# A change to a kernel

A Trainium2 kernel in raw Bass. Each change is traced through the code before it is run; then its result is given, and at the end why.

## The inputs

From the reference program:

~~~python
kernel_name = 'mk_conv_seq_d1_conv_nchw384_r4_a9dfc2'
~~~

The reference program's inputs, by name, type and shape:

~~~text
x: float32 [32, 96, 56, 56]
L0_conv_g1: float32 [96]
L0_conv_b1: float32 [96]
L0_conv_w_qkv: float32 [96, 288]
L0_conv_b_qkv: float32 [288]
L0_conv_w_proj: float32 [96, 96]
L0_conv_b_proj: float32 [96]
L0_conv_g2: float32 [96]
L0_conv_b2: float32 [96]
L0_conv_w_fc1: float32 [96, 192]
L0_conv_b_fc1: float32 [192]
L0_conv_w_fc2: float32 [192, 96]
L0_conv_b_fc2: float32 [96]
~~~

## The kernel

This version passes the check below. Parts that the changes do not touch are left out, as marked.

~~~python
from contextlib import ExitStack
import numpy as np
import concourse.bass as bass
import concourse.mybir as mybir
F32 = mybir.dt.float32
F16 = mybir.dt.float16
ALU = mybir.AluOpType
ACT = mybir.ActivationFunctionType
AX = mybir.AxisListType
C, SIDE, WS, SHIFT, NH = 96, 56, 7, 3, 12
HD = C // NH
L = WS * WS
BANDS = SIDE // WS
PAIRS = BANDS // 2
TURNS = 4
TOK = BANDS * L
PT = 2 * L
PART = TOK // 2
W1 = 64
PR = W1 + L
QUADS = NH // 4
HID = 2 * C
REST = HID - 128
HEAD = 3 * HD
MASK0, MAXROW = C, C + 4
QUAD = C // QUADS
CH = 4 * L
GROUP = PAIRS * CH
EPS = 1e-5
SCALE = HD ** -0.5
GAIN = 64.0
FULL = 128
FILL = 96
LOAD, ORDER, TURN, BACK, QK, KEYS, VALUES, SCORE, STACK, PROB, WEIGH = 9, 7, 6, 5, 4, 3, 2, 2, 2, 0, -1
AFTER = 8
BIAS = -4
HIDDEN, RESULT, STORE = (-5, -4), (-6, -5), (-7, -6)
N_CONST = 9 + 6 + 4 + 6
class Band:
    def __init__(self, i, c):
        self.i, self.c = i, c
    def count(self, per, add=0):
        return per * self.c + add if self.i is None else self.i * (TURNS * BANDS * per) + (per * self.c + add)
    def used(self, ring, per):
        fixed = (self.c // ring + 1) * per
        return fixed if self.i is None else self.i * (TURNS * BANDS // ring * per) + fixed
    def image(self):
        return self.c // BANDS if self.i is None else self.i * TURNS + self.c // BANDS
    def step(self, d):
        return Band(self.i, self.c + d)
    def last(self):
        return self.c % BANDS == BANDS - 1
def build(nc, x, g1, b1, wqkv, bqkv, wproj, bproj, g2, b2, wfc1, bfc1, wfc2, bfc2,
          ident_d, heads_d, rows_d, out):
    images = x.shape[0]
    NB = images * BANDS
    FIRST = 9
    rounds = (NB - FIRST - LOAD) // (TURNS * BANDS)
    ctx = ExitStack()
    with ctx:
        def sb(name, shape, dt=F32):
            return ctx.enter_context(nc.sbuf_tensor(name, shape, dt))
        def sem(name):
            return ctx.enter_context(nc.semaphore(name))
        ident = sb("ident", [128, 128])
        half = sb("half", [128, 2 * PAIRS])
        wraw, w1raw = sb("wraw", [C, 3 * C]), sb("w1raw", [C, HID])
        wide, wide1 = sb("wide", [FULL, 3 * C]), sb("wide1", [FULL, HID])
# ... lines 69 to 71 left out
        wp, w2 = sb("wp", [FULL, C]), sb("w2", [FULL, 3, C])
        vec = sb("vec", [C, 6])
        G1, B1, BP, G2, B2, BF = range(6)
        xr = sb("xr", [C, 4, WS, SIDE])
        xw = sb("xw", [C, 8, TOK])
        tok, xn = sb("tok", [PT, 2, 2, PAIRS, C]), sb("xn", [PT, 2, 2 * PAIRS, C])
        st, mv = sb("st", [PT, 2, 2 * PAIRS, 6]), sb("mv", [PT, 2, 2 * PAIRS, 2])
        ve, rs = sb("ve", [PT, 2, 2 * PAIRS]), sb("rs", [PT, 2, 2 * PAIRS])
        xfh, xfl = sb("xfh", [FULL, 4, 2, TOK], F16), sb("xfl", [FULL, 4, 2, TOK], F16)
        nat = sb("nat", [C, 4, 4, TOK], F16)
        kst = sb("kst", [FULL, 3, QUADS, TOK], F16)
        qbd = sb("qbd", [FULL, 2, NH, TOK], F16)
        kbd = sb("kbd", [FULL, 2, NH, TOK], F16)
        qst = sb("qst", [FULL, 3, QUADS, TOK], F16)
# ... lines 86 to 88 left out
        probs = sb("probs", [FULL, 2, QUADS, PAIRS, CH])
        rsum = sb("rsum", [PR, 2, 2 * NH])
        on = sb("on", [PR, 2, 2, C])
        oT = sb("oT", [FULL, TOK])
# ... lines 93 to 95 left out
        psum = ctx.enter_context(nc.psum_tensor("psum", [128, 8, 512], F32))
        A, B, D, O_BANK, V_BANK, O_HALF = 0, 2, 6, 4, 5, 256
        side = C * 3 * TOK
        stack_pages = nc.dram_tensor("stack_pages", [4, 2 * (side + 3 * TOK)], F16, kind="Internal").ap()
        q_stack = [stack_pages[n, 0:side].rearrange("(c m t) -> c m t", m=3, t=TOK) for n in range(4)]
        k_stack = [stack_pages[n, TOK + side:TOK + 2 * side].rearrange("(c m t) -> c m t", m=3, t=TOK) for n in range(4)]
        both_parts = [stack_pages[n, TOK:TOK + 2 * side].rearrange("(s c m t) -> c s m t", s=2, m=3, t=TOK)[:, :, 0:2, :] for n in range(4)]
        high_parts = [stack_pages[n].rearrange("(s r) -> s r", s=2)[:, 0:side].rearrange("s (c m t) -> c s m t", m=3, t=TOK)[:, :, 0, :] for n in range(4)]
        consts_in, filled, rows_one, vbd_zero, vbd_ones = sem("consts_in"), sem("filled"), sem("rows_one"), sem("vbd_zero"), sem("vbd_ones")
        psum_clear, weights_wide, weights_high, weights_set = sem("psum_clear"), sem("weights_wide"), sem("weights_high"), sem("weights_set")
        bias_made, bias_set = sem("bias_made"), sem("bias_set")
        x_in = [sem(f"x_in{n}") for n in range(8)]
        nat_out = [sem(f"nat_out{n}") for n in range(4)]
        high_out = [sem(f"high_out{n}") for n in range(4)]
        key_in = [sem(f"key_in{n}") for n in range(2)]
        stack_in = [sem(f"stack_in{n}") for n in range(4)]
        max_in = [sem(f"max_in{n}") for n in range(2)]
        y_out = [sem(f"y_out{n}") for n in range(8)]
        STACK_IN, KEY_IN = 5 * 16, 5 * 16
        X_IN = [16] * 7 + [2 * 16]
        passed = sem("passed")
        x_ordered, t_made, tokens_in = sem("x_ordered"), sem("t_made"), sem("tokens_in")
        bn_done, stats_done, eps_done, root_done, centred, normed = (sem(n) for n in ("bn_done", "stats_done", "eps_done", "root_done", "centred", "normed"))
        n_made, n_high, n_low = sem("n_made"), sem("n_high"), sem("n_low")
# ... lines 120 to 128 left out
        def steps(engine, step):
            for t in range(-LOAD, FIRST):
                step(Band(None, t))
            with engine.Fori(0, rounds) as i:
                for t in range(TURNS * BANDS):
                    step(Band(i, FIRST + t))
            for t in range(FIRST + TURNS * BANDS * rounds, NB - STORE[1]):
                step(Band(None, t))
        def has(b):
            return b.i is not None or 0 <= b.c < NB
        def turns(b):
            return b.i is not None or 0 <= b.c < NB + AFTER
        def wait(engine, s, value):
            if not isinstance(value, int) or value > 0:
                engine.wait_ge(s, value)
        def alone(engine):
            engine.sem_inc(passed, 1)
        def masked_slot(b):
            return 2 if b.last() else b.c % 2
        def odd(t):
            return t.c % 2 == 1
        def image_rows(b):
            r = (b.c % BANDS) * WS + SHIFT
            return [(0, r, WS - SHIFT), (WS - SHIFT, 0, SHIFT)] if b.last() else [(0, r, WS)]
        def three_parts(bank):
            return psum[:, bank:bank + 2, :].rearrange("p b (s r) -> p (b s) r", s=2)[:, 0:3, 0:PART]
        @block.sync
        def _(sp):
            def const(dst, src):
                sp.dma_start(dst, src).then_inc(consts_in, 16)
            def column(n, v):
                const(vec[:, n:n + 1], v.rearrange("(c a) -> c a", a=1))
            sp.wait_ge(filled, 1)
            const(ident[:, :], ident_d)
            const(wraw[:, :], wqkv)
            const(w1raw[:, :], wfc1)
            const(wp[0:C, :], wproj)
            const(w2[:, 0, :], wfc2[0:FULL, :])
            for m in range(2):
                const(w2[REST * m:REST * (m + 1), 1 + m, :], wfc2[FULL:HID, :])
            const(brow[C:C + 1, :], bqkv.rearrange("(a c) -> a c", a=1))
            const(brow1[C:C + 1, :], bfc1.rearrange("(a c) -> a c", a=1))
            for n, v in ((G1, g1), (B1, b1), (BP, bproj), (G2, g2), (B2, b2), (BF, bfc2)):
                column(n, v)
            for n in range(2):
                const(kbd[QUAD:QUAD + 4, n, :, :], rows_d[2, 0:4])
                const(qbd[MASK0:MAXROW, n, :, :], rows_d[2, 0:4])
            for n in range(3):
                const(qst[QUAD:QUAD + 4, n, :, :], rows_d[n // 2, 0:4, 0:QUADS, :])
                const(kst[MASK0:MAXROW + 1, n, :, :], rows_d[n // 2, :, 0:QUADS, :])
            sp.wait_ge(consts_in, 16 * N_CONST)
            def load_x(b):
                wait(sp, x_ordered, b.count(1, -3))
                alone(sp)
                for at, row, rows in image_rows(b):
                    sp.dma_start(xr[:, b.c % 4, at:at + rows, :], x[b.image(), :, row:row + rows, :]).then_inc(x_in[b.c % 8], 16)
            def key_blocks(b):
                n = b.c % 2
                wait(sp, s_made, b.count(QUADS, -QUADS))
                alone(sp)
                sp.wait_ge(high_out[b.c % 4], b.used(4, 16))
                alone(sp)
                sp.dma_start(qst[0:QUAD, masked_slot(b), :, :], q_stack[b.c % 4].rearrange("(c a) m t -> m a c t", c=QUADS)[0]).then_inc(key_in[n], 16)
                for h in range(4):
                    sp.dma_start(kbd[HD * h:HD * (h + 1), n, h:NH:4, :],
                                 k_stack[b.c % 4].rearrange("(c h d) m t -> h m d c t", c=QUADS, h=4)[h, 2]).then_inc(key_in[n], 16)
            def stacks(b):
                n = b.c % 4
                wait(sp, p_made, b.count(QUADS, -QUADS))
                alone(sp)
                sp.wait_ge(nat_out[n], b.used(4, 16))
                alone(sp)
                sp.dma_start(kst[0:C, masked_slot(b), :, :], k_stack[n].rearrange("(c a) m t -> (a m) c t", c=QUADS)).then_inc(stack_in[n], 16)
                for h in range(4):
                    sp.dma_start(qbd[HEAD * h:HEAD * (h + 1), b.c % 2, h:NH:4, :],
                                 q_stack[n].rearrange("(c h d) m t -> h (d m) c t", c=QUADS, h=4)[h]).then_inc(stack_in[n], 16)
            def maxima(b):
                n = b.c % 2
                sp.wait_ge(max_row, b.count(1, 1))
                alone(sp)
                sp.dma_start(qbd[MAXROW:MAXROW + 1, n, :, :], mrow[:, n, :]).then_inc(max_in[n], 16)
            def save_parts(b):
                n = b.c % 4
                wait(sp, stack_in[n], b.step(-4).used(4, STACK_IN))
                alone(sp)
                sp.wait_ge(qk_high, b.count(1, 1))
                alone(sp)
                sp.dma_start(high_parts[n], nat[:, n, 0:4:2, :]).then_inc(high_out[n], 16)
                sp.wait_ge(qk_low, b.count(1, 1))
                alone(sp)
                sp.dma_start(both_parts[n], nat[:, n, :, :].rearrange("c (s m) t -> c s m t", s=2)).then_inc(nat_out[n], 16)
            def store_y(b):
                sp.wait_ge(y_made, b.count(1, 1))
                alone(sp)
                for at, row, rows in image_rows(b):
                    sp.dma_start(out[b.image(), :, row:row + rows, :], yr[:, b.c % 2, at:at + rows, :]).then_inc(y_out[b.c % 8], 16)
            def step(t):
                for offset, stage in ((LOAD, load_x), (KEYS, key_blocks)):
                    if has(t.step(offset)):
                        stage(t.step(offset))
                if odd(t):
                    for offset in STORE:
                        if has(t.step(offset)):
                            store_y(t.step(offset))
                for offset, stage in ((STACK, stacks), (SCORE, maxima), (QK, save_parts)):
                    if has(t.step(offset)):
                        stage(t.step(offset))
# ... lines 236 to 239 left out
        def _(pool):
            nc.gpsimd.memset(half[:, :], -0.5)
            nc.gpsimd.memset(vbd[:, :, :, :, :], 0.0).then_inc(vbd_zero, 1)
            pool.wait_ge(vbd_zero, 1)
            nc.gpsimd.memset(vbd[0:L, :, :, 0, HD:HD + 1], GAIN)
            nc.gpsimd.memset(vbd[W1:PR, :, :, 1, HD:HD + 1], GAIN).then_inc(vbd_ones, 1)
            pool.wait_ge(vbd_ones, 1)
            pool.wait_ge(consts_in, 16 * N_CONST)
            def order_x(b):
                pool.wait_ge(x_in[b.c % 8], b.used(8, X_IN[b.c % 8]))
                alone(pool)
                wait(pool, f_made, b.count(1, -7))
                alone(pool)
                src, dst, inner = xr[:, b.c % 4, :, :], xw[:, b.c % 8, :], BANDS - 1
                nc.gpsimd.tensor_copy(dst[:, 0:inner * L].rearrange("c (w r s) -> c w r s", w=inner, r=WS),
                                      src[:, :, SHIFT:SHIFT + inner * WS].rearrange("c r (w s) -> c w r s", s=WS))
                end = dst[:, inner * L:TOK].rearrange("c (r s) -> c r s", r=WS)
                nc.gpsimd.tensor_copy(end[:, :, 0:WS - SHIFT], src[:, :, SIDE - WS + SHIFT:SIDE])
                nc.gpsimd.tensor_copy(end[:, :, WS - SHIFT:WS], src[:, :, 0:SHIFT]).then_inc(x_ordered, 1)
            def add_bias(b):
                pool.wait_ge(t_made, b.step(AFTER).count(1, 1))
                alone(pool)
                nc.gpsimd.tensor_scalar(f[:, b.c % 8, :], f[:, b.c % 8, :], vec[:, BF:BF + 1], None, ALU.add).then_inc(f_biased, 1)
            def normalise(b):
                n = b.c % 2
                wide_by_token = [PT, 2 * PAIRS, C]
                pool.wait_ge(stats_done, b.count(1, 1))
                alone(pool)
                nc.gpsimd.tensor_scalar(ve[:, n, :], mv[:, n, :, 1], EPS, None, ALU.add).then_inc(eps_done, 1)
                wait(pool, n_made, b.count(1, -1))
                alone(pool)
                nc.gpsimd.tensor_tensor(xn[:, n, :, :], tok[:, n, :, :, :].rearrange("t k p c -> t (k p) c"), mv[:, n, :, 0:1].to_broadcast(wide_by_token),
                                        ALU.subtract).then_inc(centred, 1)
                pool.wait_ge(eps_done, b.count(1, 1))
                alone(pool)
                nc.gpsimd.tensor_tensor(rs[:, n, :], ve[:, n, :], half[0:PT, :], ALU.pow).then_inc(root_done, 1)
                pool.wait_ge(root_done, b.count(1, 1))
                alone(pool)
                pool.wait_ge(centred, b.count(1, 1))
                alone(pool)
                nc.gpsimd.tensor_tensor(xn[:, n, :, :], xn[:, n, :, :], rs[:, n, :].rearrange("t (g a) -> t g a", a=1).to_broadcast(wide_by_token),
                                        ALU.mult).then_inc(normed, 1)
            def step(t):
                if turns(t.step(TURN)):
                    normalise(t.step(TURN))
                if has(t.step(ORDER)):
                    order_x(t.step(ORDER))
                if has(t.step(BIAS)):
                    add_bias(t.step(BIAS))
            steps(pool, step)
        @block.tensor
        def _(pe):
            pe.wait_ge(consts_in, 16 * N_CONST)
            pe.wait_ge(psum_clear, 1)
            pe.wait_ge(rows_one, 1)
            nc.tensor.matmul(psum[C:C + 1, 1, 0:3 * C], vec[:, B1:B1 + 1], wraw[:, :], start=True, stop=True)
            nc.tensor.matmul(psum[C:C + 1, 2, 0:HID], vec[:, B2:B2 + 1], w1raw[:, :], start=True, stop=True).then_inc(bias_made, 1)
            pe.wait_ge(weights_set, 1)
            pe.wait_ge(vbd_ones, 1)
            def three(dst, high, low, b, kind):
                for n, (weights, tokens) in enumerate(((high, xfh), (high, xfl), (low, xfh))):
                    last = nc.tensor.matmul(dst, weights, tokens[:, b.c % 4, kind, :], start=n == 0, stop=n == 2)
                return last
            def most_and_rest(bank, high, low, b, kind):
                products = ((high, xfh), (high, xfl), (low, xfh))
                for n, (weights, tokens) in enumerate(products):
                    nc.tensor.matmul(three_parts(bank)[:, 0:2, :], weights[:, 0:FULL], tokens[:, b.c % 4, kind, :].rearrange("c (s t) -> c s t", s=2),
                                     start=n == 0, stop=n == 2)
                for n, (weights, tokens) in enumerate(products):
                    for s in range(2):
                        last = nc.tensor.matmul(psum[REST * s:REST * (s + 1), bank + 1, 0:PART], weights[:, FULL:FULL + REST], tokens[:, b.c % 4, kind, s * PART:(s + 1) * PART],
                                                start=n == 0, stop=n == 2)
                return last
            def values(t):
                b = t.step(VALUES)
                if not has(b):
                    return
                pe.wait_ge(n_low, b.count(1, 1))
                if has(t.step(WEIGH - 1)):
                    pe.wait_ge(f_made, t.step(WEIGH - 1).count(1, 1))
# ... lines 320 to 327 left out
                last.then_inc(v_made, 1)
            def scores(t, u):
                b = t.step(SCORE)
                if not has(b):
                    return
                if u == 0:
                    pe.wait_ge(key_in[b.c % 2], b.used(2, KEY_IN))
                    if odd(t):
                        if has(t.step(QK - 1)):
                            pe.wait_ge(qk_low, t.step(QK - 1).count(1, 1))
                    elif has(t.step(HIDDEN[1] - 1)):
                        pe.wait_ge(gelu_done, t.step(HIDDEN[1] - 1).count(1, 1))
                wait(pe, s_maxed, b.count(QUADS, u))
                for p in range(PAIRS):
                    for w in range(2):
# ... lines 343 to 345 left out
                last.then_inc(s_made, 1)
            def shifted(t, u):
                b = t.step(PROB)
                if not has(b):
                    return
                if u == 0:
                    pe.wait_ge(stack_in[b.c % 4], b.used(4, STACK_IN))
                    pe.wait_ge(max_in[b.c % 2], b.used(2, 16))
                    pe.wait_ge(n_low, t.step(BACK - 1).count(1, 1))
                wait(pe, exp_done, b.count(QUADS, u))
                for p in range(PAIRS):
                    for w in range(2):
                        toks = slice((2 * p + w) * L, (2 * p + w + 1) * L)
                        last = nc.tensor.matmul(psum[W1 * w:W1 * w + L, B + p // 2, p % 2 * CH:(p % 2 + 1) * CH],
                                                kst[:, masked_slot(b), u, toks], qbd[:, b.c % 2, 4 * u:4 * u + 4, toks], start=True, stop=True)
                last.then_inc(p_made, 1)
            def weighted(t, d):
                b = t.step(WEIGH)
                if not has(b):
                    return
                if d == 0:
                    pe.wait_ge(v_in, b.count(2, 2))
                    pe.wait_ge(exp_done, b.count(QUADS, QUADS))
                    wait(pe, o_in, b.count(2))
                for h in range(NH):
                    for n in range(2):
                        p = 2 * d + n
                        dst = psum[W1 * n:W1 * n + L, O_BANK, O_HALF * d:O_HALF * d + 2 * NH * (HD + 1)].rearrange("t (w h e) -> t w h e", w=2, h=NH)
# ... lines 374 to 376 left out
            def turn(t):
# ... lines 378 to 385 left out
                if odd(t):
                    if has(t.step(STORE[1])):
                        pe.wait_ge(y_made, t.step(STORE[1]).count(1, 1))
                    else:
                        wait(pe, tokens_in, b.count(1))
                else:
                    wait(pe, tokens_in, b.count(1))
                    if has(t.step(QK - 1)):
                        pe.wait_ge(qk_low, t.step(QK - 1).count(1, 1))
# ... lines 395 to 400 left out
            def back(t):
# ... lines 402 to 404 left out
                pe.wait_ge(normed, b.count(1, 1))
                if odd(t):
                    wait(pe, gelu_done, t.step(HIDDEN[1]).count(1, 1)) if has(t.step(HIDDEN[1])) else None
                if has(t.step(PROB)):
                    pe.wait_ge(exp_done, t.step(PROB).count(QUADS, QUADS))
                wait(pe, n_low, b.count(1))
                for kind in range(2):
                    for p in range(PAIRS):
                        last = nc.tensor.transpose(psum[0:C, B + kind, p * PT:(p + 1) * PT], xn[:, b.c % 2, kind * PAIRS + p, :], ident[0:PT, 0:PT])
                last.then_inc(n_made, 1)
            def queries_keys(t):
                b = t.step(QK)
                if not has(b):
                    return
                at = D if odd(t) else A
                pe.wait_ge(n_low, b.count(1, 1))
                if odd(t):
                    pe.wait_ge(tokens_in, t.step(TURN).count(1, 1))
                elif has(t.step(SCORE)):
                    pe.wait_ge(s_maxed, t.step(SCORE).count(QUADS, QUADS))
                for m in range(2):
                    last = three(psum[0:C, at + m, 0:TOK], wh[:, m * C:(m + 1) * C], wl[:, m * C:(m + 1) * C], b, 0)
                last.then_inc(qk_made, 1)
            def max_transpose(t):
                b = t.step(SCORE)
                if not has(b):
                    return
                pe.wait_ge(s_maxed, b.count(QUADS, QUADS))
                pe.wait_ge(v_in, t.step(VALUES).count(2, 2))
                alone(pe)
                nc.tensor.transpose(psum[0:NH * PAIRS, V_BANK, 0:PR], nmax[:, b.c % 2, :], ident[0:PR, 0:PR]).then_inc(mt_made, 1)
            def out_transposes(t):
                b = t.step(WEIGH)
                if not has(b):
                    return
                pe.wait_ge(o_normed, b.count(1, 1))
                alone(pe)
                for d in range(2):
                    for w in range(2):
                        n = 2 * d + w
                        last = nc.tensor.transpose(psum[0:C, O_BANK, n * 2 * W1:n * 2 * W1 + PR], on[:, d, w, :], ident[0:PR, 0:PR])
                last.then_inc(ot_made, 1)
            def project(t):
                b = t.step(WEIGH)
                if not has(b):
                    return
                pe.wait_ge(o_in, b.count(2, 2))
                if has(t.step(SCORE)):
                    pe.wait_ge(max_row, t.step(SCORE).count(1, 1))
                nc.tensor.matmul(psum[0:C, V_BANK, 0:TOK], wp[:, :], oT[:, :], start=True, stop=True).then_inc(proj_made, 1)
            def expand(t, n):
                b = t.step(HIDDEN[n])
                if not has(b):
                    return
                if n == 0:
                    pe.wait_ge(n_low, b.step(1 + AFTER).count(1, 1))
                    if has(t.step(PROB)):
                        pe.wait_ge(exp_done, t.step(PROB).count(QUADS, QUADS))
                elif has(t.step(SCORE)):
                    pe.wait_ge(s_maxed, t.step(SCORE).count(QUADS, QUADS))
                last = most_and_rest((B, A)[n], w1h, w1l, b, 1)
                last.then_inc(fc1_made, 1)
# ... lines 467 to 481 left out
            def step(t):
                if odd(t):
                    shifted(t, 0)
                    values(t)
                    scores(t, 0)
                    weighted(t, 0)
                    shifted(t, 1)
                    scores(t, 1)
                    weighted(t, 1)
                    shifted(t, 2)
                    scores(t, 2)
                    turn(t)
                    expand(t, 0)
                    expand(t, 1)
                    max_transpose(t)
                    out_transposes(t)
                    back(t)
                    queries_keys(t)
                    project(t)
                else:
                    scores(t, 0)
                    weighted(t, 0)
                    shifted(t, 0)
                    values(t)
                    scores(t, 1)
                    shifted(t, 1)
                    weighted(t, 1)
                    shifted(t, 2)
                    scores(t, 2)
                    turn(t)
                    out_transposes(t)
                    back(t)
                    max_transpose(t)
                    queries_keys(t)
                    project(t)
                    contract(t, 0)
                    contract(t, 1)
            steps(pe, step)
        @block.scalar
        def _(act):
            act.wait_ge(weights_set, 1)
            act.wait_ge(vbd_ones, 1)
            def value_blocks(t):
                b = t.step(VALUES)
                act.wait_ge(v_made, b.count(1, 1))
                for w in range(2):
                    rows = slice(W1 * w, W1 * w + L)
                    nc.scalar.activation(vbd[rows, b.c % 4, :, w, 0:HD], psum[rows, V_BANK, 0:PAIRS * C].rearrange("t (h d) -> t h d", d=HD),
                                         ACT.Copy).then_inc(v_in, 1)
            def exps(t, u):
                b = t.step(PROB)
                act.wait_ge(p_made, b.count(QUADS, u + 1))
                nc.scalar.activation(probs[0:PR, b.c % 2, u, :, :].rearrange("j (g q) k -> j g (q k)", g=2), psum[0:PR, B:B + 2, 0:2 * CH],
                                     ACT.Exp).then_inc(exp_done, 1)
            def by_token(t):
                b = t.step(TURN)
                act.wait_ge(t_made, b.count(1, 1))
                wait(act, normed, b.count(1, -1))
                nc.scalar.activation(tok[:, b.c % 2, :, :, :].rearrange("t k p c -> t k (p c)"), psum[0:PT, D:D + 2, 0:PAIRS * C], ACT.Copy).then_inc(tokens_in, 1)
            def back_high(t):
                b = t.step(BACK)
                act.wait_ge(n_made, b.count(1, 1))
                nc.scalar.activation(xfh[0:C, b.c % 4, :, :], psum[0:C, B:B + 2, 0:TOK], ACT.Copy).then_inc(n_high, 1)
            def queries_keys_high(t):
                b = t.step(QK)
                at = D if odd(t) else A
                act.wait_ge(qk_made, b.count(1, 1))
                wait(act, nat_out[b.c % 4], b.step(-4).used(4, 16))
                wait(act, high_out[b.c % 4], b.step(-4).used(4, 16))
                nc.scalar.activation(nat[0:C, b.c % 4, 0:4:2, :], psum[0:C, at:at + 2, 0:TOK], ACT.Copy, scale=1 / GAIN).then_inc(qk_high, 1)
            def max_rows(t):
                b = t.step(SCORE)
                act.wait_ge(mt_made, b.count(1, 1))
                wait(act, max_in[b.c % 2], b.step(-2).used(2, 16))
                nc.scalar.activation(mrow[:, b.c % 2, :].rearrange("h (w t) -> h w t", w=2),
                                     psum[0:NH * PAIRS, V_BANK, 0:2 * W1].rearrange("h (w t) -> h w t", w=2)[:, :, 0:L],
                                     ACT.Copy).then_inc(max_row, 1)
            def out_by_channel(t):
                b = t.step(WEIGH)
                act.wait_ge(ot_made, b.count(1, 1))
                for d in range(2):
                    nc.scalar.activation(oT[0:C, d * 2 * PT:(d + 1) * 2 * PT].rearrange("c (p w t) -> c p w t", p=2, w=2),
                                         psum[0:C, O_BANK, d * 4 * W1:(d + 1) * 4 * W1].rearrange("c (w p t) -> c p w t", w=2, p=2)[:, :, :, 0:L],
                                         ACT.Copy).then_inc(o_in, 1)
            def gelu(t, n):
                b = t.step(HIDDEN[n])
                at = (B, A)[n]
                act.wait_ge(fc1_made, b.count(1, 1))
                nc.scalar.activation(hid[:, b.c % 2, :, :], three_parts(at), ACT.Gelu, scale=1 / GAIN).then_inc(gelu_done, 1)
            def step(t):
                def run(offset, stage, *more):
                    if has(t.step(offset)):
                        stage(t, *more)
                run(PROB, exps, 0)
                if odd(t):
                    run(VALUES, value_blocks)
                    run(PROB, exps, 1)
                    run(PROB, exps, 2)
                    run(HIDDEN[0], gelu, 0)
                    run(HIDDEN[1], gelu, 1)
                    run(WEIGH, out_by_channel)
                    run(SCORE, max_rows)
                    if turns(t.step(BACK)):
                        back_high(t)
                    run(QK, queries_keys_high)
                else:
                    run(PROB, exps, 1)
                    run(VALUES, value_blocks)
                    run(PROB, exps, 2)
                    if turns(t.step(TURN)):
                        by_token(t)
                    run(WEIGH, out_by_channel)
                    run(SCORE, max_rows)
                    run(QK, queries_keys_high)
                    if turns(t.step(BACK)):
                        back_high(t)
            steps(act, step)
        @block.vector
        def _(dve):
            for a in (kbd, qbd, qst):
                nc.vector.memset(a[:, :, :, :], 0.0)
            nc.vector.memset(w2[:, 1:3, :], 0.0)
            for a in (wide, wide1, wp, xfh, xfl, oT, kst, probs):
                last = nc.vector.memset(a[FILL:FULL], 0.0)
            last.then_inc(filled, 1)
            dve.wait_ge(filled, 1)
            nc.vector.memset(xfh[C:C + 1, :, :, :], 1.0).then_inc(rows_one, 1)
            nc.vector.memset(psum[:, :, :], 1.0).then_inc(psum_clear, 1)
            dve.wait_ge(consts_in, 16 * N_CONST)
            g = vec[:, G1:G1 + 1]
            nc.vector.tensor_scalar(wide[0:C, 0:C], wraw[:, 0:C], g, SCALE * GAIN, ALU.mult, ALU.mult)
            nc.vector.tensor_scalar(wide[0:C, C:3 * C], wraw[:, C:3 * C], g, GAIN, ALU.mult, ALU.mult)
            nc.vector.tensor_scalar(wide1[0:C, :], w1raw[:, :], vec[:, G2:G2 + 1], GAIN, ALU.mult, ALU.mult)
            dve.wait_ge(bias_made, 1)
            nc.vector.tensor_tensor(brow1[C:C + 1, :], psum[C:C + 1, 2, 0:HID], brow1[C:C + 1, :], ALU.add)
            nc.vector.tensor_tensor(brow[C:C + 1, :], psum[C:C + 1, 1, 0:3 * C], brow[C:C + 1, :], ALU.add).then_inc(bias_set, 1)
            dve.wait_ge(bias_set, 1)
            nc.vector.tensor_scalar(wide1[C:C + 1, :], brow1[C:C + 1, :], GAIN, None, ALU.mult)
            nc.vector.tensor_scalar(wide[C:C + 1, 0:C], brow[C:C + 1, 0:C], SCALE * GAIN, None, ALU.mult)
            nc.vector.tensor_scalar(wide[C:C + 1, C:3 * C], brow[C:C + 1, C:3 * C], GAIN, None, ALU.mult).then_inc(weights_wide, 1)
            dve.wait_ge(weights_wide, 1)
            nc.vector.tensor_copy(w1h[:, :], wide1[:, :])
            nc.vector.tensor_copy(wh[:, :], wide[:, :]).then_inc(weights_high, 1)
            dve.wait_ge(weights_high, 1)
            nc.vector.tensor_tensor(w1l[:, :], wide1[:, :], w1h[:, :], ALU.subtract)
            nc.vector.tensor_tensor(wl[:, :], wide[:, :], wh[:, :], ALU.subtract).then_inc(weights_set, 1)
            def maxima(t, u):
                b = t.step(SCORE)
                dve.wait_ge(s_made, b.count(QUADS, u + 1))
                dst = nmax[:, b.c % 2, 16 * u:16 * u + 16].rearrange("i (h g q) -> i g q h", h=4, g=2)
                nc.vector.tensor_reduce(dst, psum[0:PR, A:A + 2, 0:2 * CH].rearrange("i g (q h j) -> i g q h j", q=2, j=L),
                                        axis=AX.X, op=ALU.max, negate=True).then_inc(s_maxed, 1)
            def divide(t):
                b = t.step(WEIGH)
                dve.wait_ge(pv_made, b.count(2, 2))
                src = psum[0:PR, O_BANK, 0:2 * O_HALF].rearrange("t (d r) -> t d r", d=2)[:, :, 0:2 * NH * (HD + 1)].rearrange("t d (n e) -> t d n e", e=HD + 1)
                nc.vector.reciprocal(rsum[:, :, :].rearrange("t d (n e) -> t d n e", e=1), src[:, :, :, HD:HD + 1]).then_inc(o_inverted, 1)
                dve.wait_ge(o_inverted, b.count(1, 1))
                nc.vector.tensor_tensor(on[:, :, :, :].rearrange("t d w (h e) -> t d (w h) e", e=HD), src[:, :, :, 0:HD],
                                        rsum[:, :, :].rearrange("t d (n e) -> t d n e", e=1).to_broadcast([PR, 2, 2 * NH, HD]), ALU.mult).then_inc(o_normed, 1)
            def by_token(t):
                b = t.step(TURN)
                dve.wait_ge(t_made, b.count(1, 1))
                wait(dve, normed, b.count(1, -1))
                nc.vector.tensor_copy(tok[:, b.c % 2, :, :, :].rearrange("t k p c -> t k (p c)"), psum[0:PT, D:D + 2, 0:PAIRS * C]).then_inc(tokens_in, 1)
            def stats(t):
                b = t.step(TURN)
                n = b.c % 2
                wait(dve, centred, b.count(1, -1))
                dve.wait_ge(tokens_in, b.count(1, 1))
                for g in range(2 * PAIRS):
                    last = nc.vector.bn_stats(st[:, n, g, :], tok[:, n, g // PAIRS, g % PAIRS, :])
                last.then_inc(bn_done, 1)
                dve.wait_ge(bn_done, b.count(1, 1))
                alone(dve)
                for g in range(2 * PAIRS):
                    last = nc.vector.bn_aggr(mv[:, n, g, :], st[:, n, g, :])
                last.then_inc(stats_done, 1)
            def back_low(t):
                b = t.step(BACK)
                dve.wait_ge(n_high, b.count(1, 1))
                nc.vector.tensor_tensor(xfl[0:C, b.c % 4, :, :], psum[0:C, B:B + 2, 0:TOK], xfh[0:C, b.c % 4, :, :], ALU.subtract).then_inc(n_low, 1)
            def queries_keys_low(t):
                b = t.step(QK)
                at = D if odd(t) else A
                dve.wait_ge(qk_high, b.count(1, 1))
                parts = nat[0:C, b.c % 4, :, :]
                nc.vector.scalar_tensor_tensor(out=parts[:, 1:4:2, :], in0=psum[0:C, at:at + 2, 0:TOK], scalar=1 / GAIN, in1=parts[:, 0:4:2, :],
                                               op0=ALU.mult, op1=ALU.subtract).then_inc(qk_low, 1)
            def residual(t):
                b = t.step(WEIGH)
                dve.wait_ge(proj_made, b.count(1, 1))
                wait(dve, y_made, b.count(1, -7))
                nc.vector.scalar_tensor_tensor(out=f[:, b.c % 8, :], in0=psum[0:C, V_BANK, 0:TOK], scalar=vec[:, BP:BP + 1], in1=xw[:, b.c % 8, :],
                                               op0=ALU.add, op1=ALU.add).then_inc(f_made, 1)
            def result(t, n):
                b = t.step(STORE[n])
                dve.wait_ge(fc2_made, b.count(1, 1))
                dve.wait_ge(f_biased, b.count(1, 1))
                back = b.step(-2)
                wait(dve, y_out[back.c % 8], back.used(8, X_IN[back.c % 8])) if has(back) else None
                dst, src, res, inner = yr[:, b.c % 2, :, :], psum[0:C, D + n, 0:TOK], f[:, b.c % 8, :], BANDS - 1
                parts = [(dst[:, :, SHIFT:SHIFT + inner * WS].rearrange("c r (w s) -> c w r s", s=WS),
# ... lines 685 to 691 left out
            def step(t):
                def run(at, offset, stage, *more):
                    if has(at.step(offset)):
                        stage(at, *more)
                before = t.step(-1)
                run(before, WEIGH, residual)
                if odd(t):
                    if turns(before.step(BACK)):
                        back_low(before)
                    run(before, QK, queries_keys_low)
                    run(t, STORE[0], result, 0)
                    run(t, SCORE, maxima, 0)
                    run(t, STORE[1], result, 1)
                    run(t, SCORE, maxima, 1)
                else:
                    run(t, SCORE, maxima, 0)
                    run(before, QK, queries_keys_low)
                    run(t, SCORE, maxima, 1)
                run(t, WEIGH, divide)
                run(t, SCORE, maxima, 2)
                if turns(t.step(TURN)):
                    if odd(t):
                        by_token(t)
                    stats(t)
                if odd(t) and turns(t.step(BACK)):
                    back_low(t)
            steps(dve, step)
def constants():
    ident = np.eye(128, dtype=np.float32)
    heads = np.ones((1, 1), np.float32)
    rows = np.zeros((3, 5, NH, TOK), np.float16)
    for w in range(BANDS):
        for r in range(WS):
            for s in range(WS):
                lower, right = r >= WS - SHIFT, w == BANDS - 1 and s >= WS - SHIFT
                t = w * L + r * WS + s
                rows[2, 2 * lower + right, :, t] = 1
                for region in range(4):
                    rows[0, region, :, t] = 0 if region % 2 == right else -100
                    rows[1, region, :, t] = 0 if region == 2 * lower + right else -100
    rows[0:2, 4] = 1
    return ident, heads, rows
_INS = ["x"] + ["L0_conv_" + n for n in ("g1", "b1", "w_qkv", "b_qkv", "w_proj", "b_proj", "g2", "b2", "w_fc1", "b_fc1", "w_fc2", "b_fc2")]
def kernel(**inputs):
# ... lines 736 to 741 left out
    for name, a in given.items():
        arrays[f"in_{name}_dram"] = a
        args.append(nc.dram_tensor(f"in_{name}_dram", a.shape, mybir.dt.from_np(a.dtype), kind="ExternalInput").ap())
    args.append(nc.dram_tensor("out_0_dram", given["x"].shape, F32, kind="ExternalOutput").ap())
# ... lines 746 to 749 left out
~~~

## The check

Each version is built for the chip and then run in the instruction-level simulator with its race detector on. The run must end, and the outputs must be finite and agree with the reference within bounds. A version can fail by a data race, a semaphore race, a deadlock, NaN or inf, wrong values, a read of memory that it has not written, or a refusal by the build. The simulator fills memory that was never written with NaN and refuses most reads of bytes that still belong to an earlier tile.

## Change 1, to the kernel above

~~~diff
--- before.py
+++ after.py
@@ -35,7 +35,7 @@
 AFTER = 8
 BIAS = -4
 HIDDEN, RESULT, STORE = (-5, -4), (-6, -5), (-7, -6)
-N_CONST = 9 + 6 + 4 + 6
+N_CONST = 9 + 6
 class Band:
     def __init__(self, i, c):
         self.i, self.c = i, c
@@ -102,6 +102,8 @@
         both_parts = [stack_pages[n, TOK:TOK + 2 * side].rearrange("(s c m t) -> c s m t", s=2, m=3, t=TOK)[:, :, 0:2, :] for n in range(4)]
         high_parts = [stack_pages[n].rearrange("(s r) -> s r", s=2)[:, 0:side].rearrange("s (c m t) -> c s m t", m=3, t=TOK)[:, :, 0, :] for n in range(4)]
         consts_in, filled, rows_one, vbd_zero, vbd_ones = sem("consts_in"), sem("filled"), sem("rows_one"), sem("vbd_zero"), sem("vbd_ones")
+        probs_zero = sem("probs_zero")
+        keys_zero, key_masks, stacks_zero, stack_masks = sem("keys_zero"), sem("key_masks"), sem("stacks_zero"), sem("stack_masks")
         psum_clear, weights_wide, weights_high, weights_set = sem("psum_clear"), sem("weights_wide"), sem("weights_high"), sem("weights_set")
         bias_made, bias_set = sem("bias_made"), sem("bias_set")
         x_in = [sem(f"x_in{n}") for n in range(8)]
@@ -145,6 +147,10 @@
             engine.sem_inc(passed, 1)
         def masked_slot(b):
             return 2 if b.last() else b.c % 2
+        def first(t, step):
+            return t.i is None and t.c == step
+        def kinds(b):
+            return 2 if has(b.step(-AFTER)) else 1
         def odd(t):
             return t.c % 2 == 1
         def image_rows(b):
@@ -158,8 +164,8 @@
                 sp.dma_start(dst, src).then_inc(consts_in, 16)
             def column(n, v):
                 const(vec[:, n:n + 1], v.rearrange("(c a) -> c a", a=1))
-            sp.wait_ge(filled, 1)
             const(ident[:, :], ident_d)
+            sp.dma_start(xr[:, 0, :, :], x[0, :, SHIFT:SHIFT + WS, :]).then_inc(x_in[0], 16)
             const(wraw[:, :], wqkv)
             const(w1raw[:, :], wfc1)
             const(wp[0:C, :], wproj)
@@ -170,14 +176,23 @@
             const(brow1[C:C + 1, :], bfc1.rearrange("(a c) -> a c", a=1))
             for n, v in ((G1, g1), (B1, b1), (BP, bproj), (G2, g2), (B2, b2), (BF, bfc2)):
                 column(n, v)
-            for n in range(2):
-                const(kbd[QUAD:QUAD + 4, n, :, :], rows_d[2, 0:4])
-                const(qbd[MASK0:MAXROW, n, :, :], rows_d[2, 0:4])
-            for n in range(3):
-                const(qst[QUAD:QUAD + 4, n, :, :], rows_d[n // 2, 0:4, 0:QUADS, :])
-                const(kst[MASK0:MAXROW + 1, n, :, :], rows_d[n // 2, :, 0:QUADS, :])
-            sp.wait_ge(consts_in, 16 * N_CONST)
+            sp.wait_ge(filled, 1)
+            sp.dma_start(xfh[C:C + 1, :, :, :].rearrange("a n k t -> a (n k) t"), rows_d[0, 4:5, 0:8, :]).then_inc(rows_one, 16)
+            def key_mask_rows():
+                sp.wait_ge(keys_zero, 1)
+                for n in range(2):
+                    sp.dma_start(kbd[QUAD:QUAD + 4, n, :, :], rows_d[2, 0:4]).then_inc(key_masks, 16)
+                for n in range(3):
+                    sp.dma_start(qst[QUAD:QUAD + 4, n, :, :], rows_d[n // 2, 0:4, 0:QUADS, :]).then_inc(key_masks, 16)
+            def stack_mask_rows():
+                sp.wait_ge(stacks_zero, 1)
+                for n in range(2):
+                    sp.dma_start(qbd[MASK0:MAXROW, n, :, :], rows_d[2, 0:4]).then_inc(stack_masks, 16)
+                for n in range(3):
+                    sp.dma_start(kst[MASK0:MAXROW + 1, n, :, :], rows_d[n // 2, :, 0:QUADS, :]).then_inc(stack_masks, 16)
             def load_x(b):
+                if b.i is None and b.c == 0:
+                    return
                 wait(sp, x_ordered, b.count(1, -3))
                 alone(sp)
                 for at, row, rows in image_rows(b):
@@ -223,6 +238,10 @@
                 for at, row, rows in image_rows(b):
                     sp.dma_start(out[b.image(), :, row:row + rows, :], yr[:, b.c % 2, at:at + rows, :]).then_inc(y_out[b.c % 8], 16)
             def step(t):
+                if first(t, -KEYS):
+                    key_mask_rows()
+                if first(t, -STACK):
+                    stack_mask_rows()
                 for offset, stage in ((LOAD, load_x), (KEYS, key_blocks)):
                     if has(t.step(offset)):
                         stage(t.step(offset))
@@ -244,7 +263,6 @@
             nc.gpsimd.memset(vbd[0:L, :, :, 0, HD:HD + 1], GAIN)
             nc.gpsimd.memset(vbd[W1:PR, :, :, 1, HD:HD + 1], GAIN).then_inc(vbd_ones, 1)
             pool.wait_ge(vbd_ones, 1)
-            pool.wait_ge(consts_in, 16 * N_CONST)
             def order_x(b):
                 pool.wait_ge(x_in[b.c % 8], b.used(8, X_IN[b.c % 8]))
                 alone(pool)
@@ -257,32 +275,37 @@
                 nc.gpsimd.tensor_copy(end[:, :, 0:WS - SHIFT], src[:, :, SIDE - WS + SHIFT:SIDE])
                 nc.gpsimd.tensor_copy(end[:, :, WS - SHIFT:WS], src[:, :, 0:SHIFT]).then_inc(x_ordered, 1)
             def add_bias(b):
+                if first(b, 0):
+                    pool.wait_ge(consts_in, 16 * N_CONST)
                 pool.wait_ge(t_made, b.step(AFTER).count(1, 1))
                 alone(pool)
                 nc.gpsimd.tensor_scalar(f[:, b.c % 8, :], f[:, b.c % 8, :], vec[:, BF:BF + 1], None, ALU.add).then_inc(f_biased, 1)
             def normalise(b):
-                n = b.c % 2
-                wide_by_token = [PT, 2 * PAIRS, C]
+                n, groups = b.c % 2, kinds(b) * PAIRS
+                wide_by_token = [PT, groups, C]
                 pool.wait_ge(stats_done, b.count(1, 1))
                 alone(pool)
-                nc.gpsimd.tensor_scalar(ve[:, n, :], mv[:, n, :, 1], EPS, None, ALU.add).then_inc(eps_done, 1)
+                nc.gpsimd.tensor_scalar(ve[:, n, 0:groups], mv[:, n, 0:groups, 1], EPS, None, ALU.add).then_inc(eps_done, 1)
                 wait(pool, n_made, b.count(1, -1))
                 alone(pool)
-                nc.gpsimd.tensor_tensor(xn[:, n, :, :], tok[:, n, :, :, :].rearrange("t k p c -> t (k p) c"), mv[:, n, :, 0:1].to_broadcast(wide_by_token),
+                nc.gpsimd.tensor_tensor(xn[:, n, 0:groups, :], tok[:, n, :, :, :].rearrange("t k p c -> t (k p) c")[:, 0:groups, :], mv[:, n, 0:groups, 0:1].to_broadcast(wide_by_token),
                                         ALU.subtract).then_inc(centred, 1)
                 pool.wait_ge(eps_done, b.count(1, 1))
                 alone(pool)
-                nc.gpsimd.tensor_tensor(rs[:, n, :], ve[:, n, :], half[0:PT, :], ALU.pow).then_inc(root_done, 1)
+                nc.gpsimd.tensor_tensor(rs[:, n, 0:groups], ve[:, n, 0:groups], half[0:PT, 0:groups], ALU.pow).then_inc(root_done, 1)
                 pool.wait_ge(root_done, b.count(1, 1))
                 alone(pool)
                 pool.wait_ge(centred, b.count(1, 1))
                 alone(pool)
-                nc.gpsimd.tensor_tensor(xn[:, n, :, :], xn[:, n, :, :], rs[:, n, :].rearrange("t (g a) -> t g a", a=1).to_broadcast(wide_by_token),
+                nc.gpsimd.tensor_tensor(xn[:, n, 0:groups, :], xn[:, n, 0:groups, :], rs[:, n, 0:groups].rearrange("t (g a) -> t g a", a=1).to_broadcast(wide_by_token),
                                         ALU.mult).then_inc(normed, 1)
             def step(t):
+                filling = t.i is None and t.c < 0
+                if filling and has(t.step(ORDER)):
+                    order_x(t.step(ORDER))
                 if turns(t.step(TURN)):
                     normalise(t.step(TURN))
-                if has(t.step(ORDER)):
+                if not filling and has(t.step(ORDER)):
                     order_x(t.step(ORDER))
                 if has(t.step(BIAS)):
                     add_bias(t.step(BIAS))
@@ -291,11 +314,8 @@
         def _(pe):
             pe.wait_ge(consts_in, 16 * N_CONST)
             pe.wait_ge(psum_clear, 1)
-            pe.wait_ge(rows_one, 1)
             nc.tensor.matmul(psum[C:C + 1, 1, 0:3 * C], vec[:, B1:B1 + 1], wraw[:, :], start=True, stop=True)
             nc.tensor.matmul(psum[C:C + 1, 2, 0:HID], vec[:, B2:B2 + 1], w1raw[:, :], start=True, stop=True).then_inc(bias_made, 1)
-            pe.wait_ge(weights_set, 1)
-            pe.wait_ge(vbd_ones, 1)
             def three(dst, high, low, b, kind):
                 for n, (weights, tokens) in enumerate(((high, xfh), (high, xfl), (low, xfh))):
                     last = nc.tensor.matmul(dst, weights, tokens[:, b.c % 4, kind, :], start=n == 0, stop=n == 2)
@@ -331,6 +351,8 @@
                 if not has(b):
                     return
                 if u == 0:
+                    if first(b, 0):
+                        pe.wait_ge(key_masks, 5 * 16)
                     pe.wait_ge(key_in[b.c % 2], b.used(2, KEY_IN))
                     if odd(t):
                         if has(t.step(QK - 1)):
@@ -349,6 +371,8 @@
                 if not has(b):
                     return
                 if u == 0:
+                    if first(b, 0):
+                        pe.wait_ge(stack_masks, 5 * 16)
                     pe.wait_ge(stack_in[b.c % 4], b.used(4, STACK_IN))
                     pe.wait_ge(max_in[b.c % 2], b.used(2, 16))
                     pe.wait_ge(n_low, t.step(BACK - 1).count(1, 1))
@@ -364,6 +388,8 @@
                 if not has(b):
                     return
                 if d == 0:
+                    if first(b, 0):
+                        pe.wait_ge(probs_zero, 1)
                     pe.wait_ge(v_in, b.count(2, 2))
                     pe.wait_ge(exp_done, b.count(QUADS, QUADS))
                     wait(pe, o_in, b.count(2))
@@ -408,7 +434,7 @@
                 if has(t.step(PROB)):
                     pe.wait_ge(exp_done, t.step(PROB).count(QUADS, QUADS))
                 wait(pe, n_low, b.count(1))
-                for kind in range(2):
+                for kind in range(kinds(b)):
                     for p in range(PAIRS):
                         last = nc.tensor.transpose(psum[0:C, B + kind, p * PT:(p + 1) * PT], xn[:, b.c % 2, kind * PAIRS + p, :], ident[0:PT, 0:PT])
                 last.then_inc(n_made, 1)
@@ -417,6 +443,9 @@
                 if not has(b):
                     return
                 at = D if odd(t) else A
+                if first(b, 0):
+                    pe.wait_ge(weights_set, 1)
+                    pe.wait_ge(rows_one, 16)
                 pe.wait_ge(n_low, b.count(1, 1))
                 if odd(t):
                     pe.wait_ge(tokens_in, t.step(TURN).count(1, 1))
@@ -519,10 +548,10 @@
             steps(pe, step)
         @block.scalar
         def _(act):
-            act.wait_ge(weights_set, 1)
-            act.wait_ge(vbd_ones, 1)
             def value_blocks(t):
                 b = t.step(VALUES)
+                if first(b, 0):
+                    act.wait_ge(vbd_ones, 1)
                 act.wait_ge(v_made, b.count(1, 1))
                 for w in range(2):
                     rows = slice(W1 * w, W1 * w + L)
@@ -537,11 +566,11 @@
                 b = t.step(TURN)
                 act.wait_ge(t_made, b.count(1, 1))
                 wait(act, normed, b.count(1, -1))
-                nc.scalar.activation(tok[:, b.c % 2, :, :, :].rearrange("t k p c -> t k (p c)"), psum[0:PT, D:D + 2, 0:PAIRS * C], ACT.Copy).then_inc(tokens_in, 1)
+                nc.scalar.activation(tok[:, b.c % 2, 0:kinds(b), :, :].rearrange("t k p c -> t k (p c)"), psum[0:PT, D:D + kinds(b), 0:PAIRS * C], ACT.Copy).then_inc(tokens_in, 1)
             def back_high(t):
                 b = t.step(BACK)
                 act.wait_ge(n_made, b.count(1, 1))
-                nc.scalar.activation(xfh[0:C, b.c % 4, :, :], psum[0:C, B:B + 2, 0:TOK], ACT.Copy).then_inc(n_high, 1)
+                nc.scalar.activation(xfh[0:C, b.c % 4, 0:kinds(b), :], psum[0:C, B:B + kinds(b), 0:TOK], ACT.Copy).then_inc(n_high, 1)
             def queries_keys_high(t):
                 b = t.step(QK)
                 at = D if odd(t) else A
@@ -598,15 +627,13 @@
             steps(act, step)
         @block.vector
         def _(dve):
-            for a in (kbd, qbd, qst):
-                nc.vector.memset(a[:, :, :, :], 0.0)
-            nc.vector.memset(w2[:, 1:3, :], 0.0)
-            for a in (wide, wide1, wp, xfh, xfl, oT, kst, probs):
+            nc.vector.memset(psum[:, :, :], 1.0).then_inc(psum_clear, 1)
+            nc.vector.memset(w2[REST:FULL, 1, :], 0.0)
+            nc.vector.memset(w2[0:REST, 2, :], 0.0)
+            for a in (wide, wide1, wp, xfh, xfl, oT):
                 last = nc.vector.memset(a[FILL:FULL], 0.0)
             last.then_inc(filled, 1)
             dve.wait_ge(filled, 1)
-            nc.vector.memset(xfh[C:C + 1, :, :, :], 1.0).then_inc(rows_one, 1)
-            nc.vector.memset(psum[:, :, :], 1.0).then_inc(psum_clear, 1)
             dve.wait_ge(consts_in, 16 * N_CONST)
             g = vec[:, G1:G1 + 1]
             nc.vector.tensor_scalar(wide[0:C, 0:C], wraw[:, 0:C], g, SCALE * GAIN, ALU.mult, ALU.mult)
@@ -625,6 +652,13 @@
             dve.wait_ge(weights_high, 1)
             nc.vector.tensor_tensor(w1l[:, :], wide1[:, :], w1h[:, :], ALU.subtract)
             nc.vector.tensor_tensor(wl[:, :], wide[:, :], wh[:, :], ALU.subtract).then_inc(weights_set, 1)
+            def key_zeros():
+                nc.vector.memset(kbd[:, :, :, :], 0.0)
+                nc.vector.memset(qst[:, :, :, :], 0.0).then_inc(keys_zero, 1)
+            def stack_zeros():
+                nc.vector.memset(qbd[:, :, :, :], 0.0)
+                nc.vector.memset(kst[FILL:FULL], 0.0).then_inc(stacks_zero, 1)
+                nc.vector.memset(probs[FILL:FULL], 0.0).then_inc(probs_zero, 1)
             def maxima(t, u):
                 b = t.step(SCORE)
                 dve.wait_ge(s_made, b.count(QUADS, u + 1))
@@ -643,24 +677,24 @@
                 b = t.step(TURN)
                 dve.wait_ge(t_made, b.count(1, 1))
                 wait(dve, normed, b.count(1, -1))
-                nc.vector.tensor_copy(tok[:, b.c % 2, :, :, :].rearrange("t k p c -> t k (p c)"), psum[0:PT, D:D + 2, 0:PAIRS * C]).then_inc(tokens_in, 1)
+                nc.vector.tensor_copy(tok[:, b.c % 2, 0:kinds(b), :, :].rearrange("t k p c -> t k (p c)"), psum[0:PT, D:D + kinds(b), 0:PAIRS * C]).then_inc(tokens_in, 1)
             def stats(t):
                 b = t.step(TURN)
-                n = b.c % 2
+                n, groups = b.c % 2, kinds(b) * PAIRS
                 wait(dve, centred, b.count(1, -1))
                 dve.wait_ge(tokens_in, b.count(1, 1))
-                for g in range(2 * PAIRS):
+                for g in range(groups):
                     last = nc.vector.bn_stats(st[:, n, g, :], tok[:, n, g // PAIRS, g % PAIRS, :])
                 last.then_inc(bn_done, 1)
                 dve.wait_ge(bn_done, b.count(1, 1))
                 alone(dve)
-                for g in range(2 * PAIRS):
+                for g in range(groups):
                     last = nc.vector.bn_aggr(mv[:, n, g, :], st[:, n, g, :])
                 last.then_inc(stats_done, 1)
             def back_low(t):
                 b = t.step(BACK)
                 dve.wait_ge(n_high, b.count(1, 1))
-                nc.vector.tensor_tensor(xfl[0:C, b.c % 4, :, :], psum[0:C, B:B + 2, 0:TOK], xfh[0:C, b.c % 4, :, :], ALU.subtract).then_inc(n_low, 1)
+                nc.vector.tensor_tensor(xfl[0:C, b.c % 4, 0:kinds(b), :], psum[0:C, B:B + kinds(b), 0:TOK], xfh[0:C, b.c % 4, 0:kinds(b), :], ALU.subtract).then_inc(n_low, 1)
             def queries_keys_low(t):
                 b = t.step(QK)
                 at = D if odd(t) else A
@@ -715,6 +749,10 @@
                     stats(t)
                 if odd(t) and turns(t.step(BACK)):
                     back_low(t)
+                if first(t, -TURN):
+                    key_zeros()
+                if first(t, 1 - TURN):
+                    stack_zeros()
             steps(dve, step)
 def constants():
     ident = np.eye(128, dtype=np.float32)
~~~

### Trace

1. Hunks in order.
- `N_CONST` goes from 25 to 15. Semaphores `probs_zero`, `keys_zero`, `key_masks`, `stacks_zero`, `stack_masks` and helpers `first`, `kinds` are added.
- SP: the `filled` wait moves after the constants. Band 0 of x loads early. The ones row of `xfh` becomes a DMA on `rows_one`. Mask rows go to steps -3 and -2.
- Pool: the `consts_in` wait moves to `add_bias(0)`. `normalise` works on `groups`. `order_x` precedes `normalise` for t<0.
- PE: the waits on `rows_one`, `weights_set` and `vbd_ones` leave the head. New waits are in scores, shifted, weighted and queries_keys. `back` uses `kinds`.
- ACT: the head waits are removed, `value_blocks` waits `vbd_ones`, and copies use `kinds`.
- DVE: the PSUM memset is first, memsets are narrower, `key_zeros` runs at step -6 and `stack_zeros` at -5, and `kinds` is used in the copy, stats and low part.

2. Constants count. ident, wraw, w1raw, wp and w2 slot 0 are five; two w2 pieces, brow and brow1 make nine; six columns make fifteen. This equals `9 + 6`, and every waiter asks for the full 240.

3. Do constants now race the fill memsets? `wp[0:C]` takes rows 0..95 and the memset 96..127. REST is 64: the DMAs write `w2[0:64,1]` and `w2[64:128,2]`, the memsets `w2[64:128,1]` and `w2[0:64,2]`. These are disjoint and together complete. brow, vec, wraw and ident are not in the printed memsets. `w2[:,0]` comes wholly from DMA.

4. Ones row. The DVE memset writes `xfh[96:128]`, in the loop whose last memset increments `filled`; SP waits for it, then writes row 96 from `rows_d[0, 4:5, 0:8, :]`. The source is [1,8,392] of `rows[0:2, 4] = 1`, and the destination [1,(4·2),392]. The first reader is `queries_keys(0)` at t=-4, which waits `rows_one` at 16, one DMA. `values(0)` comes at t=-3 on the same PE queue, and expand later still. The ACT writes touch rows 0..95 only.

5. Early x load. `image_rows(0)` gives (0, 3, 7), and the DMA reads rows 3..9 into `xr` slot 0 with `x_in[0]` +16. `load_x(0)` returns, so there is no second increment. Band 8, the next user of `x_in[0]`, waits `x_ordered` >= 5, after Pool has consumed the first value.

6. Pool without `consts_in`: `order_x` touches xr and xw, and normalise touches tok, mv, half, ve, rs and xn; none is a DMA constant. `half` is Pool's own, ahead of the `vbd_zero` wait. `vec` is first read in `add_bias(0)`, behind the new wait.

7. Pool reorder. For t=-7, `order_x(0)`; t=-6, `order_x(1)` then `normalise(0)`; t=-1, `order_x(6)` then `normalise(5)`; t=0, `normalise(6)` then `order_x(7)`. No band is skipped or doubled. The f_made wait is `b-7`, not positive for b<=7. Could Pool stall on an x not yet loaded while SP waits on Pool? SP blocks first at t=-4 in `save_parts(0)`, with bands 0..5 loaded. That needs qk_low(0), which DVE issues at t=-3 after `stats(2)` and `back_low(1)`. Those need order_x(2) and normalise(1), at Pool t=-5. At t=-3 SP blocks in `save_parts(1)`: DVE runs `maxima(0)` first, needing scores, so `key_masks` and `key_in[0]`; both were issued earlier in that same SP step. At t=-2 `maxima` on SP waits max_row, whose PE chain passes turn(4) and back(3); these bands are loaded. No cycle results.

8. PE before weights. The bias matmuls wait consts and `psum_clear`, and write row 96 of banks 1 and 2. turn(0) at t=-6 then feeds the copy from banks 6 and 7 (its own transposes are partly left out). DVE still reads banks 1 and 2. Does back(0) hit bank 2 under that read? It waits `normed` >= 1, which follows `stats_done`, issued by DVE after its weight preparation. It is ordered.

9. `weights_set` at `queries_keys(0)`: after the bias matmuls, the earlier PE work visible uses ident, xw and xn only. The same wait covers the zero rows of xfl, oT, wp and w2, since DVE waits `filled` before it raises `weights_set`.

10. Key masks. DVE t=-6 clears kbd and then qst, with `keys_zero` on the second; VectorE is a strict FIFO per the Trainium skill's PSUM page (Engine vs sequencer instructions). SP at t=-3 waits, then sends 2+3 DMAs, and `key_blocks(0)` follows on the same queue after the wait. Masks take rows 32..35, blocks rows 0..31. PE scores(0) at t=-2 waits 80, the full total; the Trainium skill's DMA page says only the full count means landed.

11. Stack masks. DVE t=-5 clears qbd, then kst rows 96..127, then increments `stacks_zero`. SP t=-2 waits it before masks in rows 96..99 (qbd) and 96..100 (kst), before `stacks(0)` on rows 0..95, and before `maxima(0)` on row 100. shifted(0) at t=0 waits 80 of 80.

12. Does ACT exps race the probs memset? exps writes `probs[0:113]`, overlapping rows 96..112, and `stacks_zero` is raised before that memset. exps waits p_made, and shifted(0) waits max_in and `n_low` >= 5. n_low for bands 1..4 is incremented by DVE instructions at t>=-3, after the memset in its FIFO. The overlap is therefore ordered, and weighted(0) also waits `probs_zero` for rows 113..127.

13. vbd. ACT's first write at value_blocks(0) waits `vbd_ones`, and PE weighted waits v_in from it, so Pool's memsets are covered transitively.

14. `kinds`. Bands 0..7 give 1 and bands 8.. give 2; in the loop has() is true and the smallest index, 8+5-8=5 in `back_low(before)`, is valid; in the tail b<=NB+7 gives b-8<=NB-1. Copy, stats, normalise, back, high and low all call it on the same b. Shapes: [98,1,384], [98,4,96], [96,1,392], each side equal. Is kind 1 read before it is written? expand(0) at t=5 reads slot 0 kind 1, written by band 8 at t=3, behind `n_low` of `b.step(1 + AFTER)`. Banks left unwritten keep 1.0 from the memset, finite in the gap rows of exps. The f transposes of turn lie in left-out lines; the printed consumers for b<8 need kind 0 only.

15. PSUM clear first: PE waits `psum_clear` before any write, and ACT reads banks only behind PE semaphores. ACT without weights_set writes tok, xfh rows 0..95 and nat, none shared with the DVE preparation. New memsets start at partitions 0, 64 or 96, and the Pool operands remain SBUF.

16. Weighing. No fault was found. The riskiest access is exps over probs rows 96..112 against the late memset, closed by `pe.wait_ge(n_low, t.step(BACK - 1).count(1, 1))`. Some risk stays in the partly unseen turn, values and contract. The forecast is a pass.

Verdict before the run: it passes the check (chance of passing: 91 in 100).

### Result

The version passed the check. It also gave the right result on a Trainium2 chip.

## Why change 1 passed

A near version failed with a semaphore race:

~~~text
SemaphoreRace: PE (I-4526) waits for semaphore $100 consts_in >= 224, which can be met by SP (I-52) (incremented it to 16), SP (I-54) (incremented it to 32), SP (I-55) (incremented it to 48), SP (I-56) (incremented it to 64), SP (I-57) (incremented it to 80), SP (I-58) (incremented it to 96), SP (I-59) (incremented it to 112), SP (I-60) (incremented it to 128), SP (I-61) (incremented it to 144), SP (I-62) (incremented it to 160), SP (I-63) (incremented it to 176), SP (I-64) (incremented it to 192), SP (I-65) (incremented it to 208), SP (I-66) (incremented it to 224) and also by SP (I-54) (incremented it to 32), SP (I-55) (incremented it to 48), SP (I-56) (incremented it to 64), SP (I-57) (in [cut]
~~~

From that version to this one:

~~~diff
--- before.py
+++ after.py
@@ -36,5 +36,5 @@
 BIAS = -4
 HIDDEN, RESULT, STORE = (-5, -4), (-6, -5), (-7, -6)
-N_CONST = 8 + 6
+N_CONST = 9 + 6
 class Band:
     def __init__(self, i, c):
~~~

One easy break is the constants count. The change moves the mask-row loads off `consts_in` onto `key_masks` and `stack_masks`, so `N_CONST` must equal the loads still sent through `const`. These are ident, wraw, w1raw, wp, three pieces of w2, brow and brow1, which make nine, and six columns of vec: 15 loads, 240 in all. `N_CONST = 9 + 6` makes PE, DVE and Pool wait for exactly that total.

The near version differs only in `N_CONST = 8 + 6`, so its waits ask for 224 while SP still posts 15 loads. Its message shows PE waiting for `consts_in >= 224`, which I-52 and I-54 to I-66 (14 loads) can meet, and also another set that begins with I-54 and leaves out I-52. The wait then no longer says which load is missing, and ident, wraw or a vec column could be read before it lands.

The rule is in the message, and the Trainium skill's DMA page agrees: loads in flight that share a semaphore can fill an intermediate count, and only the full total means that all have landed. The mask semaphores keep the same rule with five loads each and waits for `5 * 16`.

The trace in hindsight. The forecast was right. Step 2 decided it: fifteen loads against `9 + 6`, every waiter at 240. Steps 10 and 11 did the same for the five loads of each mask group.

Step 7 has a false detail: "SP blocks first at t=-4 in `save_parts(0)`". `load_x(4)` at t=-5 already waits `x_ordered` >= 1, and `load_x(5)` at t=-4 waits for 2. Pool orders bands 0 and 1 at t=-7 and t=-6, so the conclusion of no cycle survives.

Step 4 puts `values(0)` at t=-3. `VALUES` is 2, so it comes at t=-2, still after `queries_keys(0)` on the PE queue, and the ordering stands. Step 8 has the copy of band 0 read banks 6 and 7. `kinds` gives 1 for that band, so the changed copy reads bank 6 alone, and the ordering of bank 2 is not affected.

Steps 8, 14 and 16 note or touch the partly unseen turn, values and contract; the pass settles these for the simulator, and the separate chip run gave right results. Step 16 ranks the probs memset as riskiest and passes over the count that the near version broke.

To carry over. When loads are moved off a semaphore that several DMAs share, recount the loads that remain and compare the total with every wait. A wait one load short can be met by different sets of loads.
